# A change to a kernel

A Trainium2 kernel in raw Bass. Each change is traced through the code before it is run; then its result is given, and at the end why.

## The inputs

From the reference program:

~~~python
kernel_name = 'mk_vit_tower_d1_tok_img1024_r4_b50127'
~~~

The reference program's inputs, by name, type and shape:

~~~text
x: float32 [64, 3, 96, 96]
L0_tok_W: float32 [256, 768]
L0_tok_b: float32 [256]
L0_tok_class_token: float32 [1, 1, 256]
L0_tok_pos_embedding: float32 [1, 37, 256]
L0_attn_Wq: float32 [256, 256]
L0_attn_bq: float32 [256]
L0_attn_Wk: float32 [256, 256]
L0_attn_bk: float32 [256]
L0_attn_Wv: float32 [256, 256]
L0_attn_bv: float32 [256]
L0_attn_Wo: float32 [256, 256]
L0_attn_bo: float32 [256]
L0_attn_R: float32 [16, 16]
L0_ffn_rms_w: float32 [256]
L0_ffn_gate_w: float32 [8, 256]
L0_ffn_W1: float32 [8, 256, 1024]
L0_ffn_b1: float32 [8, 1024]
L0_ffn_W2: float32 [8, 1024, 256]
L0_ffn_b2: float32 [8, 256]
~~~

## The kernel

This version passes the check below. Parts that the changes do not touch are left out, as marked.

~~~python
from contextlib import ExitStack
import concourse.bass as bass
from concourse import mybir
F32 = mybir.dt.float32
F32R = mybir.dt.float32r
I32 = mybir.dt.int32
ALU = mybir.AluOpType
ACT = mybir.ActivationFunctionType
AX = mybir.AxisListType
P = 128
IMGS, N = 64, 37
T = IMGS * N
NT = -(-T // P)
D = 256
KD = D // P
PIX = 768
KP = PIX // P
# ... lines 18 to 22 left out
NE, FF = 8, 1024
KF = FF // P
NS = (T + NE * (P - 1)) // P
LN_EPS, RMS_EPS, Z_EPS = 1e-5, 1e-6, 1e-8
KB = 1024
def pipeline(eng, n, skew, body, first=None, by=2):
    lo = first or (skew + 1 + by) // by * by
    hi = n // by * by
    for i in range(lo):
        body(i, i % by)
    with eng.Fori(lo // by, hi // by) as j:
        for u in range(by):
            body(by * j + u, u)
    for i in range(hi, n + skew):
        body(i, i % by)
def inside(i, n):
    return not isinstance(i, int) or 0 <= i < n
def after(eng, sem, count):
# ... lines 41 to 47 stand in the diff
        def at(name, shape, dt, offset):
            return nc.alloc_sbuf_tensor_at(name, shape, dt, offset=offset)
        def sem(name):
            return ctx.enter_context(nc.semaphore(name))
        arena_bytes = 212832
        base = -(-nc.sbuf_base // 32) * 32
        ctx.enter_context(nc.sbuf_tensor("arena", [P, arena_bytes // 4], F32))
        class Region:
            def __init__(self, start, end):
                self.at, self.end = start, end
            def put(self, name, shape, dt):
                size = 4
                for s in shape[1:]:
                    size *= s
                size = -(-size // 32) * 32
                t = at(name, shape, dt, base + self.at)
                self.at += size
                assert self.at <= self.end, (name, self.at, self.end)
                return t
        EB = 4 * (KD * FF + KF * D)
        wff = at("wff", [P, NE, KD * FF + KF * D], F32, base)
        WEMB = KP * D
        WQKV = 3 * KD * D
        top0 = NE * EB
        low = Region(0, 2 * EB)
        wemb_hi = low.put("wemb_hi", [P, KP, D], F32R)
        wemb_lo = low.put("wemb_lo", [P, KP, D], F32R)
        x_raw = [low.put(f"x_raw{p}", [P, KP + 1, P], F32) for p in range(2)]
# ... lines 76 to 84 left out
        w_raw = late1.put("w_raw", [P, WEMB + WQKV + KD * D], F32)
# ... lines 86 to 93 left out
        top = Region(top0, arena_bytes)
        cst = top.put("cst", [P, 5 * P + 2], F32)
        ident, mask = cst[:, 0:P], cst[:, P:2 * P]
        upper, ones = cst[:, 2 * P:3 * P], cst[:, 3 * P:4 * P]
        iota = cst[:, 4 * P:5 * P]
        valid = cst[:, 5 * P:5 * P + 1]
        id1 = top.put("id1", [P, NT], F32)
        small = top.put("small", [P, (3 + 1 + NE) * KD], F32)
        b_c = small[:, 0:3 * KD].rearrange("p (a k) -> p a k", k=KD)
        rms_c = small[:, 3 * KD:4 * KD]
# ... lines 104 to 110 stand in the diff
        bn = [top.put(f"bn{p}", [P, 6], F32) for p in range(2)]
        gidx = top.put("gidx", [P, NS], I32)
        sidx = top.put("sidx", [P, NS], I32)
        slot_score = top.put("slot_score", [P, NS], F32)
        gi = [top.put(f"gi{p}", [P, 1], I32) for p in range(2)]
        si = [top.put(f"si{p}", [P, 1], I32) for p in range(2)]
        spare = top.put("spare", [P, 1], F32)
        e_tile = top.put("e_tile", [P, NS], I32)
        t19_0 = top.put("t19_0", [P, NT], F32)
        t19_1 = top.put("t19_1", [P, NT], F32)
        t19_2 = top.put("t19_2", [P, NT], F32)
# ... lines 122 to 124 left out
        b1_bc = top.put("b1_bc", [P, NE, FF], F32)
        b2_bc = top.put("b2_bc", [P, NE, D], F32)
        work_start = top.at
# ... lines 128 to 151 left out
        oh = [work3.put(f"oh{p}", [P, KD, P], F32R) for p in range(4)]
        ol = [work3.put(f"ol{p}", [P, KD, P], F32R) for p in range(4)]
        work3b = Region(work.at, arena_bytes)
        g_tok = [work3b.put(f"g_tok{p}", [P, D], F32) for p in range(4)]
# ... lines 156 to 162 stand in the diff
        tot = rr.put("tot", [P, NE, NT], F32)
        mx = rr.put("mx", [P, NT], F32)
        t19 = [t19_0, t19_1, t19_2] + [rr.put(f"t19_{i}", [P, NT], F32) for i in range(3, 6)]
        slot_i = rr.put("slot_i", [P, NT], I32)
        st_i = rr.put("st_i", [P, NT], I32)
        sp_i = rr.put("sp_i", [P, NT], I32)
        t8 = [rr.put(f"t8_{i}", [P, NE], F32) for i in range(6)]
        t8i = rr.put("t8i", [P, NE], I32)
        t26 = [rr.put(f"t26_{i}", [P, NS], F32) for i in range(3)]
        cmp26 = rr.put("cmp26", [P, NS, NE], F32)
# ... lines 173 to 208 stand in the diff
        CST = 16 * 5
# ... lines 210 to 233 stand in the diff
            with sp.Fori(1, NT // 2) as j:
                load_x(2 * j, 0)
                load_x(2 * j + 1, 1)
            load_x(NT - 1, (NT - 1) % 2)
            def load_expert(e, done):
                sp.dma_start(wff[:, e, 0:KD * FF].rearrange("p (k f) -> p k f", k=KD),
                             W1[e].rearrange("(k p) f -> p k f", p=P)).then_inc(done, 16)
                sp.dma_start(wff[:, e, KD * FF:].rearrange("p (k d) -> p k d", k=KF),
                             W2[e].rearrange("(k p) d -> p k d", p=P)).then_inc(done, 16)
            sp.wait_ge(S.xn_lo_ready, NT)
            load_expert(0, S.wff_in)
            load_expert(1, S.wff_in)
            sp.wait_ge(S.out_ready, NG)
            for e in range(2, 5):
                load_expert(e, S.wff_in)
# ... lines 249 to 259 stand in the diff
            sp.dma_start(b2_bc[:], b2[None].broadcast_to([P, NE, D])).then_inc(S.bias_in, 16)
        @block.gpsimd
        def _(pool):
            nc.gpsimd.memset(rbd_raw[:], 0.0).then_inc(S.rbd_zero, 1)
            for p in range(2):
                nc.gpsimd.memset(kp[p][:, :, :, N:], 0.0).then_inc(S.zeroed, 1)
# ... lines 266 to 278 stand in the diff
                    after(pool, S.emb_mm if h else S.emb_half, i - 1)
                    ks = slice(h * HB, h * HB + HB)
                    nc.gpsimd.tensor_tensor(x_lo[p][:, ks, :], x_raw[p][:, ks, :], x_hi[p][:, ks, :].bitcast(F32),
                                            ALU.subtract).then_inc(S.x_lo_ready, 1)
            pipeline(pool, NT, 0, body)
            pool.wait_ge(S.xn_lo_ready, NT)
            nc.gpsimd.memset(outT[:, :, T:], 0.0).then_inc(S.tail_zero, 1)
            def low_out(i, p):
                settle(pool, S.oh_ready, i + 1, S.cst_in, CST)
                after(pool, S.wo_mm, i - 3)
# ... lines 289 to 305 stand in the diff
                pool.wait_ge(S.gi_ready, t + 1)
                nc.gpsimd.tensor_tensor(spare[:], spare[:], spare[:], ALU.add)
                nc.gpsimd.indirect_dma_start(
# ... lines 309 to 314 stand in the diff
                pool.wait_ge(S.si_ready, t + 1)
                nc.gpsimd.tensor_tensor(spare[:], spare[:], spare[:], ALU.add)
                nc.gpsimd.indirect_dma_start(
                    out_rows, bass.IndirectOffsetOnAxis(ap=si[p][:, 0:1], axis=0), o_sb[p][:], None,
                    bounds_check=T - 1, oob_is_err=False).then_inc(o_saved[p], 16)
            def body4(t, p):
                if inside(t, NS):
                    gather(t, p)
                if inside(t - 3, NS):
                    scatter(t - 3, 1 - p)
            pipeline(pool, NS, 3, body4)
            pool.wait_ge(S.o_saved0, 16 * (NS // 2))
# ... lines 327 to 335 stand in the diff
                    for h in range(2):
# ... lines 337 to 342 stand in the diff
                    nc.scalar.activation(std[:, p:p + 1], mvt[p][:, 1:2], ACT.Sqrt,
                                         bias=eps_ln[:, 0:1]).then_inc(S.std_ready, 1)
                j = i - 3
                if inside(j, NT):
                    act.wait_ge(S.xhat_T, j + 1)
# ... lines 348 to 354 stand in the diff
                    nc.scalar.mul(r_hi[:], rbd_raw[:], 0.25).then_inc(S.w_hi, 1)
            pipeline(act, NT, 3, body)
            def proj(g, mm, pair, hi, hi_ready, sq, sq_ready, bias_row, free):
                act.wait_ge(mm, g + 1)
# ... lines 359 to 367 left out
            def pairs(g, js):
                for j in js:
                    act.wait_ge(S.pair_T, 4 * g + j + 1)
                    after(act, S.kv_mm, 4 * g + j - 1)
                    nc.scalar.copy(kv_t[j % 2][:], bk(6 + j % 2)).then_inc(S.pair_ready, 1)
            def attend(i, p):
# ... lines 374 to 385 left out
                if inside(g, NG):
                    act.wait_ge(S.fq_mm, g + 1)
                    after(act, S.o_mm, g - 1)
                    nc.scalar.activation(qp[p][:], bank[0][:, :, 0:GC], ACT.Exp).then_inc(S.qp_ready, 1)
# ... lines 390 to 394 left out
            def high_out(i, p):
                if inside(i, NT):
                    after(act, S.wo_mm, i - 3)
                    nc.scalar.copy(oh[p][:], outT[:, :, bass.ds(i * P, P)]).then_inc(S.oh_ready, 1)
                j = i - 2
                if inside(j, NT):
                    act.wait_ge(S.h2_bn, j + 1)
                    nc.scalar.copy(h_tok[:, bass.ds(j, 1), :].rearrange("p a d -> p (a d)"),
                                   bk((p + 2) % 4)[:, 0:D]).then_inc(S.h2_kept, 1)
            act.wait_ge(S.out_ready, NG)
            act.wait_ge(S.tail_zero, 1)
            pipeline(act, NT, 2, high_out, 4, 4)
            act.wait_ge(S.mv_ready, NT)
# ... lines 408 to 444 stand in the diff
                                ALU.add).then_inc(S.tab_sum, 1)
            dve.wait_ge(S.tab_sum, 2)
            dve.wait_ge(S.tab_done, 1)
            V.tensor_copy(tab[0:N, :], tab_raw[0:N, :])
            V.tensor_copy(tab_tmp[64:64 + N, :], tab_raw[64:64 + N, :]).then_inc(S.tab_hi, 1)
            dve.wait_ge(S.tab_hi, 1)
            V.tensor_tensor(tab[64:64 + N, :], tab_raw[64:64 + N, :], tab_tmp[64:64 + N, :].bitcast(F32),
# ... lines 452 to 457 stand in the diff
                    dve.wait_ge(S.emb_mm, j + 1)
                    V.tensor_copy(h_tok[:, bass.ds(j, 1), :].rearrange("p a d -> p (a d)"),
                                  bk(1 - p)[:, 0:D]).then_inc(S.h_ready, 1)
                    V.bn_stats(bn[1 - p][:], bk(1 - p)[:, 0:D]).then_inc(S.bn_done, 1)
# ... lines 462 to 464 left out
                if inside(j, NT):
                    dve.wait_ge(S.std_ready, j + 1)
                    V.reciprocal(rstd[:, p:p + 1], std[:, p:p + 1]).then_inc(S.rstd_ready, 1)
# ... lines 468 to 470 left out
                    V.tensor_scalar(xhat[p][:], h_tok[:, bass.ds(j, 1), :].rearrange("p a d -> p (a d)"),
                                    mvt[p][:, 0:1], rstd[:, p:p + 1],
                                    ALU.subtract, ALU.mult).then_inc(S.xhat_ready, 1)
# ... lines 474 to 496 left out
            def low_part(g, pair, bias_row, hi, hi_ready, other, lo, lo_ready, free):
# ... lines 498 to 500 left out
                for m in range(KD):
                    ins = V.scalar_tensor_tensor(lo[:, m, :], bank[pair][:, m, 0:GC], b_c[:, bias_row, m:m + 1],
                                                 hi[:, m, :].bitcast(F32), ALU.add, ALU.subtract)
                ins.then_inc(lo_ready, 1)
            def mask_kv(g, p, half_i):
                dve.wait_ge(S.kv_mm, 4 * g + 2 * half_i + 2)
                after(dve, S.o_mm, g)
                for u in range(2):
                    ins = V.tensor_tensor(kv_sb[:, half_i, u, :].rearrange("p (a c) -> p a c", a=4),
# ... lines 510 to 512 left out
            def attend(i, p):
# ... lines 514 to 528 left out
                if inside(h, NG):
# ... lines 530 to 532 left out
                    V.tensor_tensor(outT[:, :, bass.ds(h * GC, GC)], bank[2][:, :, 0:GC], s_sb[:],
                                    ALU.mult).then_inc(S.out_ready, 1)
            pipeline(dve, NG, 1, attend, 2)
            def stats(i, p):
                dve.wait_ge(S.wo_mm, i + 1)
                V.bn_stats(bn[p % 2][:], bk(p)[:, 0:D]).then_inc(S.h2_bn, 1)
                settle(dve, S.h2_bn, i + 1, S.cst_in, CST)
                V.bn_aggr(mvt[p % 2][:], bn[p % 2][:]).then_inc(S.h2_mv, 1)
                dve.wait_ge(S.h2_mv, i + 1)
                V.tensor_copy(mv[:, bass.ds(i, 1), :].rearrange("p a s -> p (a s)"), mvt[p % 2][:]).then_inc(S.mv_ready, 1)
            pipeline(dve, NT, 0, stats, by=4)
            steps = [0]
            def step(ins, name=None):
                steps[0] += 1
                ins.then_inc(S.batch, 1)
                dve.wait_ge(S.batch, steps[0])
            dve.wait_ge(S.rt_act, 1)
            step(V.reciprocal(rstd[:], std[:]))
            step(V.tensor_tensor(t19[1][:], rstd[:], rstd[:], ALU.mult))
            V.tensor_tensor(t19[0][:], t19[1][:], mv[:, :, 1], ALU.mult).then_inc(S.rt_pe, 1)
# ... lines 553 to 669 stand in the diff
                return nc.tensor.matmul(o, lhsT, rhs, start=first, stop=last, skip_group_check=True)
            def mm3(o, w, x, first, last):
# ... lines 672 to 679 stand in the diff
                    after(pe, S.bn_done, i - 1)
# ... lines 681 to 690 stand in the diff
                    pe.wait_ge(S.xhat_ready, j + 1)
                    after(pe, S.xn_lo_ready, j - 1)
                    for k in range(KD):
                        ins = nc.tensor.transpose(bk(2 + p)[:, k * P:(k + 1) * P], xhat[p][:, k * P:(k + 1) * P], ident)
# ... lines 695 to 780 left out
            def wo(i, p):
# ... lines 782 to 785 left out
                pe.wait_ge(S.ol_ready, i + 1)
# ... lines 787 to 789 left out
                ins.then_inc(S.wo_mm, 1)
            pe.wait_ge(S.bo_ready, 1)
            pipeline(pe, NT, 0, wo, by=4)
            def gate_tile(i, p):
                if inside(i, NT):
                    pe.wait_ge(S.g_ready, i + 1)
                    after(pe, S.gT_ready, i - 1)
                    for k in range(KD):
                        ins = nc.tensor.transpose(bk(2 + p % 2)[:, k * P:(k + 1) * P], g_tok[p][:, k * P:(k + 1) * P], ident)
                    ins.then_inc(S.gT_mm, 1)
                j = i - 1
# ... lines 801 to 852 stand in the diff
                    pe.wait_ge(S.actT_a, t + 1)
# ... lines 854 to 864 stand in the diff
    from concourse.bass_utils import run_bass_kernel_spmd
    f = np.float32
    def blocks(w):
        k, m = w.shape
# ... lines 869 to 872 left out
    xin = np.zeros((NT, P, KP + 1, P), x.dtype)
# ... lines 874 to 881 left out
    w_all = np.concatenate([blocks(np.asarray(inputs[n]).T) for n in
# ... lines 883 to 885 left out
        np.eye(P, dtype=f), (head[:, None] == head[None, :]).astype(f),
        (np.arange(P)[:, None] < np.arange(P)[None, :]).astype(f), np.ones((P, P), f),
        np.tile(np.arange(P, dtype=f), (P, 1)),
# ... lines 889 to 891 left out
    small = np.concatenate([np.asarray(inputs[n]).reshape(KD, P).T for n in
# ... lines 893 to 908 left out
~~~

## The check

Each version is built for the chip and then run in the instruction-level simulator with its race detector on. The run must end, and the outputs must be finite and agree with the reference within bounds. A version can fail by a data race, a semaphore race, a deadlock, NaN or inf, wrong values, a read of memory that it has not written, or a refusal by the build. The simulator fills memory that was never written with NaN and refuses most reads of bytes that still belong to an earlier tile.

## Change 1, to the kernel above

~~~diff
--- before.py
+++ after.py
@@ -41,7 +41,8 @@
     if not isinstance(count, int) or count > 0:
         eng.wait_ge(sem, count)
 def settle(eng, sem, count, settled, value):
-    eng.wait_ge(settled, value)
+    if not isinstance(count, int):
+        eng.wait_ge(settled, value)
     eng.wait_ge(sem, count)
 def vit_kernel(nc, xin, w_all, Rm, tok_b, cls_tok, pos, small_d, bo, W1, b1, W2, b2, consts, ids, out):
     with ExitStack() as ctx:
@@ -104,7 +105,10 @@
         gate_sb = small[:, 4 * KD:].rearrange("p (k e) -> p k e", k=KD)
         eps_ln = top.put("eps_ln", [P, 1], F32)
         eps_z = top.put("eps_z", [P, 1], F32)
+        gate_rms = top.put("gate_rms", [P, KD, NE], F32)
+        unit = top.put("unit", [P, NE * NT], F32)
         mv = top.put("mv", [P, NT, 2], F32)
+        mr = top.put("mr", [P, NT, 2], F32)
         std = top.put("std", [P, NT], F32)
         rstd = top.put("rstd", [P, NT], F32)
         mvt = [top.put(f"mvt{p}", [P, 2], F32) for p in range(2)]
@@ -156,7 +160,6 @@
         gT = [work3b.put(f"gT{p}", [P, KD, P], F32) for p in range(2)]
         R = NE * NT
         rr = Region(h_start, bias_start)
-        logit = rr.put("logit", [P, NE, NT], F32)
         onehot = rr.put("onehot", [P, NE, NT], F32)
         rt1 = rr.put("rt1", [P, NE, NT], F32)
         rt2 = rr.put("rt2", [P, NE, NT], F32)
@@ -173,36 +176,37 @@
         st_hot = rr.put("st_hot", [P, NT, NS], F32)
         sc_hi = rr.put("sc_hi", [P, NT], F32R)
         payload = rr.put("payload", [P, NT, 3, NS], F32R)
-        sp_hot = [rr.put(f"sp_hot{p}", [P, P], F32R) for p in range(2)]
+        sp_hot = Region(work_start, arena_bytes).put("sp_hot", [P, NT, P], F32R)
         ffn_a, ffn_b = Region(h_start, bias_start), Region(work_start, arena_bytes)
         act_f = [ffn_a.put(f"act_f{p}", [P, FF], F32) for p in range(2)]
         actT = [ffn_a.put(f"actT{p}", [P, KF, P], F32) for p in range(2)]
         h2c = [ffn_a.put(f"h2c{p}", [P, D], F32) for p in range(2)]
         y_sb = ffn_a.put("y_sb", [P, D], F32)
-        row = [ffn_b.put(f"row{p}", [P, 2 * D], F32) for p in range(2)]
+        row = [ffn_b.put(f"row{p}", [P, D + 2], F32) for p in range(2)]
+        x_sb = [ffn_b.put(f"x_sb{p}", [P, D], F32) for p in range(2)]
         xT = [ffn_b.put(f"xT{p}", [P, KD, P], F32) for p in range(2)]
         o_sb = [ffn_b.put(f"o_sb{p}", [P, D], F32) for p in range(2)]
         bank = [ctx.enter_context(nc.psum_tensor(f"bank{i}", [P, 2, 512], F32)) for i in range(4)]
         def bk(i):
             return bank[i // 2][:, i % 2, :]
-        rows_d = nc.dram_tensor("rows_scratch", [NT * P, 2 * D], F32).ap()
+        rows_d = nc.dram_tensor("rows_scratch", [NT * P, D + 2], F32).ap()
         out_rows = out.rearrange("b n d -> (b n) d")
         s = {}
         for name in (
-            "w_in tab_in cst_in zeroed w_emb_hi w_emb_split w_hi w_split tab_sum tab_hi tab_lo tab_done blk_done rbd_zero r_in "
+            "w_in0 w_in1 w_rest_in tab_in cst_in zeroed w_emb_hi w_emb_lo w_hi w_split tab_sum tab_hi tab_lo tab_done blk_done rbd_zero r_in "
             "x_in0 x_in1 x_hi_ready x_lo_ready emb_half emb_mm h_ready bn_done var_ready std_ready rstd_ready xhat_ready "
             "xhat_T xn_hi_ready xn_lo_ready tail_zero bo_hi bo_ready "
             "v_mm q_mm k_mm v_ready q_hi_ready q_lo_ready sq_ready k_hi_ready k_lo_ready sk_ready fq_mm fk_mm "
             "qp_ready kp_ready pair_T pair_ready kv_mm kv_ready z_ready s_mm o_mm s_copied out_ready "
-            "oh_ready ol_ready wo_mm h2_bn h2_mv h2_kept mv_ready batch g_ready g_saved0 g_saved1 g_saved2 g_saved3 h2_saved gT_mm gT_ready logits_mm "
-            "rt rt_act rt_pe hot_ready hot_mm payload_ready table_mm tables "
+            "oh_ready ol_ready wo_mm h2_bn h2_mv h2_kept mv_ready batch mr_ready g_ready h2_saved gate_done gT_mm gT_ready logits_mm "
+            "rt rt_act rt_pe st_hot_ready hot_ready hot_mm payload_ready payload_pool gather_table tables "
             "wff_in bias_in "
-            "gi_ready si_ready row_in0 row_in1 row_copied x_T xT_ready s1_mm pre_act act_ready act_T actT_a actT_b s2_mm y_ready o_ready "
+            "gi_ready si_ready row_in0 row_in1 x_ready row_copied x_T xT_ready s1_mm pre_act act_ready act_T actT_a actT_b s2_mm y_ready o_ready "
             "o_saved0 o_saved1"
         ).split():
             s[name] = sem(name)
         S = type("S", (), s)
-        x_in, g_saved = [S.x_in0, S.x_in1], [S.g_saved0, S.g_saved1, S.g_saved2, S.g_saved3]
+        x_in = [S.x_in0, S.x_in1]
         row_in, o_saved = [S.row_in0, S.row_in1], [S.o_saved0, S.o_saved1]
         block = ctx.enter_context(nc.Block())
         QC = WEMB + WQKV
@@ -210,24 +214,25 @@
         HB = KP // 2
         @block.sync
         def _(sp):
-            sp.dma_start(w_raw[:, 0:WEMB], w_all[:, 0:WEMB]).then_inc(S.w_in, 16)
+            def load_x(i, p):
+                after(sp, S.x_lo_ready, 2 * (i - 1))
+                sp.dma_start(x_raw[p][:], xin[bass.ds(i, 1)].rearrange("a p k t -> (a p) k t")
+                             if not isinstance(i, int) else xin[i]).then_inc(x_in[p], 16)
+            wh = HB * D
+            sp.dma_start(w_raw[:, 0:wh], w_all[:, 0:wh]).then_inc(S.w_in0, 16)
+            load_x(0, 0)
+            sp.dma_start(w_raw[:, wh:WEMB], w_all[:, wh:WEMB]).then_inc(S.w_in1, 16)
             for o in (0, 64):
                 sp.dma_start(tab_raw[o:o + N, :], pos[0]).then_inc(S.tab_in, 16)
                 sp.dma_start(tab_add[o:o + 1, :], cls_tok[0]).then_inc(S.tab_in, 16)
                 sp.dma_start(tab_add[o + 1:o + N, :], tok_b[None, :].broadcast_to([N - 1, D])).then_inc(S.tab_in, 16)
-            def load_x(i, p):
-                after(sp, S.x_lo_ready, 2 * (i - 1))
-                sp.dma_start(x_raw[p][:], xin[bass.ds(i, 1)].rearrange("a p k t -> (a p) k t")
-                             if not isinstance(i, int) else xin[i]).then_inc(x_in[p], 16)
-            load_x(0, 0)
+            load_x(1, 1)
             sp.dma_start(cst[:], consts).then_inc(S.cst_in, 16)
+            sp.dma_start(small[:], small_d).then_inc(S.cst_in, 16)
             sp.dma_start(id1[:], ids).then_inc(S.cst_in, 16)
-            sp.dma_start(small[:], small_d).then_inc(S.cst_in, 16)
             for o in (0, 64):
                 sp.dma_start(bo_raw[o:o + 1, :], bo[None, :]).then_inc(S.cst_in, 16)
-            load_x(1, 1)
-            sp.wait_ge(S.w_in, 16)
-            sp.dma_start(w_raw[:, WEMB:], w_all[:, WEMB:]).then_inc(S.w_in, 16)
+            sp.dma_start(w_raw[:, WEMB:], w_all[:, WEMB:]).then_inc(S.w_rest_in, 16)
             sp.wait_ge(S.rbd_zero, 1)
             for h in range(P // HD):
                 sp.dma_start(rbd_raw[h * HD:(h + 1) * HD, h * HD:(h + 1) * HD], Rm).then_inc(S.r_in, 16)
@@ -249,11 +254,11 @@
             for i in range(0, NT, 4):
                 n = min(4, NT - i)
                 sp.wait_ge(S.h2_kept, i + n)
-                sp.dma_start(rows_d[i * P:(i + n) * P, D:].rearrange("(i p) d -> p i d", p=P),
+                sp.dma_start(rows_d[i * P:(i + n) * P, 0:D].rearrange("(i p) d -> p i d", p=P),
                              h_tok[:, i:i + n, :]).then_inc(S.h2_saved, 16)
-            for e in range(NE):
-                sp.wait_ge(S.g_ready, 2 * e + 2)
-                sp.dma_start(b1_bc[:, e, :], b1[e:e + 1, :].broadcast_to([P, FF])).then_inc(S.bias_in, 16)
+            sp.wait_ge(S.mr_ready, 1)
+            sp.dma_start(rows_d[:, D:].rearrange("(i p) d -> p i d", p=P), mr[:]).then_inc(S.h2_saved, 16)
+            sp.dma_start(b1_bc[:], b1[None].broadcast_to([P, NE, FF])).then_inc(S.bias_in, 16)
             sp.wait_ge(S.ol_ready, NT)
             for e in range(5, NE):
                 load_expert(e, S.wff_in)
@@ -266,13 +271,8 @@
                 nc.gpsimd.memset(vt[p][:, :, :, N:], 0.0).then_inc(S.zeroed, 1)
             nc.gpsimd.memset(eps_ln[:], LN_EPS).then_inc(S.zeroed, 1)
             nc.gpsimd.memset(spare[:], 0.0)
+            nc.gpsimd.memset(unit[:], 1.0)
             nc.gpsimd.memset(eps_z[:], Z_EPS).then_inc(S.zeroed, 1)
-            pool.wait_ge(S.w_in, 16)
-            pool.wait_ge(S.w_emb_hi, 1)
-            nc.gpsimd.tensor_tensor(wemb_lo[:].rearrange("p k d -> p (k d)"), w_raw[:, 0:WEMB],
-                                    wemb_hi[:].rearrange("p k d -> p (k d)").bitcast(F32),
-                                    ALU.subtract).then_inc(S.w_emb_split, 1)
-            pool.wait_ge(S.cst_in, CST)
             def body(i, p):
                 for h in range(2):
                     settle(pool, S.x_hi_ready, 2 * i + h + 1, S.cst_in, CST)
@@ -289,17 +289,14 @@
                 nc.gpsimd.tensor_tensor(ol[p][:], outT[:, :, bass.ds(i * P, P)], oh[p][:].bitcast(F32),
                                         ALU.subtract).then_inc(S.ol_ready, 1)
             pipeline(pool, NT, 0, low_out, by=4)
-            def save_g(i, p):
-                pool.wait_ge(S.g_ready, i + 1)
-                pool.dma_start(rows_d[bass.ds(i * P, P), 0:D], g_tok[p][:]).then_inc(g_saved[p], 16)
-            pipeline(pool, NT, 0, save_g, by=4)
-            pool.wait_ge(S.tables, 1)
-            pool.wait_ge(S.h2_saved, 16 * 5)
-            for p in range(4):
-                pool.wait_ge(g_saved[p], 16 * len(range(p, NT, 4)))
+            pool.wait_ge(S.st_hot_ready, 1)
+            for c, val in ((0, id1[:]), (2, t19_2[:])):
+                nc.gpsimd.tensor_tensor(payload[:, :, c, :], st_hot[:], val[:, :, None].broadcast_to([P, NT, NS]),
+                                        ALU.mult).then_inc(S.payload_pool, 1)
+            pool.wait_ge(S.h2_saved, 16 * 6)
             def gather(t, p):
-                pool.wait_ge(S.tables, 1)
-                after(pool, S.x_T, t - 1)
+                pool.wait_ge(S.gather_table, 1)
+                after(pool, S.x_ready, t - 1)
                 after(pool, S.row_copied, t - 1)
                 after(pool, row_in[p], 16 * (t // 2))
                 nc.gpsimd.tensor_copy(gi[p][:], gidx[:, bass.ds(t, 1)]).then_inc(S.gi_ready, 1)
@@ -309,6 +306,8 @@
                     row[p][:], None, rows_d, bass.IndirectOffsetOnAxis(ap=gi[p][:, 0:1], axis=0)
                 ).then_inc(row_in[p], 16)
             def scatter(t, p):
+                if isinstance(t, int):
+                    pool.wait_ge(S.tables, 1)
                 settle(pool, S.o_ready, t + 1, S.tables, 1)
                 after(pool, o_saved[p], 16 * (t // 2))
                 nc.gpsimd.tensor_copy(si[p][:], sidx[:, bass.ds(t, 1)]).then_inc(S.si_ready, 1)
@@ -327,9 +326,11 @@
             pool.wait_ge(S.o_saved1, 16 * (NS // 2))
         @block.scalar
         def _(act):
-            act.wait_ge(S.w_in, 16)
-            nc.scalar.copy(wemb_hi[:].rearrange("p k d -> p (k d)"), w_raw[:, 0:WEMB]).then_inc(S.w_emb_hi, 1)
-            act.wait_ge(S.zeroed, 6)
+            def w_half(h):
+                act.wait_ge(S.w_in1 if h else S.w_in0, 16)
+                nc.scalar.copy(wemb_hi[:, h * HB:(h + 1) * HB, :].rearrange("p k d -> p (k d)"),
+                               w_raw[:, h * HB * D:(h + 1) * HB * D]).then_inc(S.w_emb_hi, 1)
+            w_half(0)
             def body(i, p):
                 if inside(i, NT):
                     act.wait_ge(x_in[p], 16 * (i // 2 + 1))
@@ -337,6 +338,10 @@
                         after(act, S.emb_mm if h else S.emb_half, i - 1)
                         ks = slice(HB, KP + 1) if h else slice(0, HB)
                         nc.scalar.copy(x_hi[p][:, ks, :], x_raw[p][:, ks, :]).then_inc(S.x_hi_ready, 1)
+                    if isinstance(i, int) and i == 0:
+                        w_half(1)
+                    if isinstance(i, int) and i == 1:
+                        act.wait_ge(S.zeroed, 6)
                 j = i - 2
                 if inside(j, NT):
                     act.wait_ge(S.var_ready, j + 1)
@@ -348,7 +353,7 @@
                     nc.scalar.copy(xn_hi[:, :, bass.ds(j * P, P)],
                                    bk(3 - p)[:, 0:D].rearrange("p (k t) -> p k t", k=KD)).then_inc(S.xn_hi_ready, 1)
                 if isinstance(i, int) and i == 2:
-                    act.wait_ge(S.w_in, 32)
+                    act.wait_ge(S.w_rest_in, 16)
                     nc.scalar.copy(wq_hi[:].rearrange("p a k d -> p (a k d)"), w_raw[:, WEMB:QC]).then_inc(S.w_hi, 1)
                     nc.scalar.copy(wo_hi[:].rearrange("p k d -> p (k d)"), w_raw[:, QC:]).then_inc(S.w_hi, 1)
                     act.wait_ge(S.r_in, 16 * (P // HD))
@@ -408,37 +413,42 @@
             nc.scalar.activation(std[:], mv[:, :, 1], ACT.Sqrt, bias=eps_ln[:, 0:1]).then_inc(S.rt_act, 1)
             act.wait_ge(S.batch, 3)
             nc.scalar.activation(std[:], t19[0][:], ACT.Sqrt).then_inc(S.rt_act, 1)
-            def scale_gT(i, p):
+            def copy_gT(i, p):
                 act.wait_ge(S.gT_mm, i + 1)
                 after(act, S.logits_mm, i - 1)
-                for k in range(KD):
-                    ins = nc.scalar.mul(gT[p][:, k, :], bk(2 + p)[:, k * P:(k + 1) * P], rms_c[:, k:k + 1])
-                ins.then_inc(S.gT_ready, 1)
-            pipeline(act, NT, 0, scale_gT)
-            act.wait_ge(S.rt, 5)
+                nc.scalar.copy(gT[p][:].rearrange("p k t -> p (k t)"), bk(2 + p)[:, 0:D]).then_inc(S.gT_ready, 1)
+            pipeline(act, NT, 0, copy_gT)
+            act.wait_ge(S.rt, 3)
             nc.scalar.activation(rt2[:], rt1[:], ACT.Exp).then_inc(S.rt_act, 1)
-            def body4(t, p):
+            def body4(i, p):
+                t, q = i - 1, 1 - p
                 if inside(t, NS):
                     act.wait_ge(S.x_T, t + 1)
                     after(act, S.s1_mm, t - 1)
                     for k in range(KD):
-                        ins = nc.scalar.mul(xT[p][:, k, :], bk(6)[:, k * P:(k + 1) * P], rms_c[:, k:k + 1])
+                        ins = nc.scalar.mul(xT[q][:, k, :], bk(6)[:, k * P:(k + 1) * P], rms_c[:, k:k + 1])
                     ins.then_inc(S.xT_ready, 1)
-                t = t - 2
+                t = i - 3
                 if inside(t, NS):
                     act.wait_ge(S.act_T, t + 1)
                     after(act, S.s2_mm, t - 1)
-                    nc.scalar.copy(actT[p][:, 0:KF // 2, :].rearrange("p k t -> p (k t)"), bk(4)).then_inc(S.actT_a, 1)
-                t, p = t + 1, 1 - p
+                    nc.scalar.copy(actT[q][:, 0:KF // 2, :].rearrange("p k t -> p (k t)"), bk(4)).then_inc(S.actT_a, 1)
+                t = i - 2
                 if inside(t, NS):
                     act.wait_ge(S.pre_act, t + 1)
                     nc.scalar.activation(act_f[p][:], act_f[p][:], ACT.Silu).then_inc(S.act_ready, 1)
             act.wait_ge(S.tables, 1)
-            pipeline(act, NS, 2, body4)
+            pipeline(act, NS, 3, body4)
         @block.vector
         def _(dve):
             V = nc.vector
             V.memset(tab[:].bitcast(F32), 0.0).then_inc(S.tab_done, 1)
+            for h in range(2):
+                dve.wait_ge(S.w_emb_hi, h + 1)
+                V.tensor_tensor(wemb_lo[:, h * HB:(h + 1) * HB, :].rearrange("p k d -> p (k d)"),
+                                w_raw[:, h * HB * D:(h + 1) * HB * D],
+                                wemb_hi[:, h * HB:(h + 1) * HB, :].rearrange("p k d -> p (k d)").bitcast(F32),
+                                ALU.subtract).then_inc(S.w_emb_lo, 1)
             dve.wait_ge(S.tab_in, 96)
             for o in (0, 64):
                 V.tensor_tensor(tab_raw[o:o + N, :], tab_raw[o:o + N, :], tab_add[o:o + N, :],
@@ -452,6 +462,7 @@
                             ALU.subtract).then_inc(S.tab_done, 1)
             dve.wait_ge(S.cst_in, CST)
             V.tensor_scalar(blk[:], mask, -0.5 / HD, None, ALU.mult).then_inc(S.blk_done, 1)
+            V.tensor_tensor(gate_rms[:], gate_sb, rms_c[:, :, None].broadcast_to([P, KD, NE]), ALU.mult).then_inc(S.gate_done, 1)
             def body(i, p):
                 j = i - 1
                 if inside(j, NT):
@@ -553,117 +564,156 @@
             dve.wait_ge(S.rt_pe, 1)
             step(V.tensor_scalar(t19[0][:], t19[0][:], RMS_EPS, None, ALU.add))
             dve.wait_ge(S.rt_act, 2)
+            V.tensor_copy(mr[:, :, 0], mv[:, :, 0])
             step(V.reciprocal(t19[2][:], std[:]))
-            step(V.tensor_tensor(rstd[:], rstd[:], t19[2][:], ALU.mult))
+            V.tensor_tensor(mr[:, :, 1], rstd[:], t19[2][:], ALU.mult).then_inc(S.mr_ready, 1)
             def norm2(i, p):
                 after(dve, S.gT_mm, i - 3)
-                after(dve, g_saved[p], 16 * (i // 4))
                 V.tensor_scalar(g_tok[p][:], h_tok[:, bass.ds(i, 1), :].rearrange("p a d -> p (a d)"),
-                                mv[:, bass.ds(i, 1), 0], rstd[:, bass.ds(i, 1)],
+                                mr[:, bass.ds(i, 1), 0], mr[:, bass.ds(i, 1), 1],
                                 ALU.subtract, ALU.mult).then_inc(S.g_ready, 1)
             dve.wait_ge(S.h2_kept, NT)
+            dve.wait_ge(S.mr_ready, 1)
             pipeline(dve, NT, 0, norm2, by=4)
             def it(x):
                 return x[:, None, :].broadcast_to([P, NE, NT])
             def ex(x):
                 return x[:, :, None].broadcast_to([P, NE, NT])
             tiles_last = "p e i -> p i e"
-            count = [0]
-            def rstep(ins):
-                count[0] += 1
+            flat = "p e i -> p (e i)"
+            done = {}
+            def r(name, ins):
+                done[name] = len(done) + 1
                 ins.then_inc(S.rt, 1)
-                dve.wait_ge(S.rt, count[0])
+            def need(name):
+                dve.wait_ge(S.rt, done[name])
             dve.wait_ge(S.h2_saved, 16 * 5)
             dve.wait_ge(S.logits_mm, NT)
-            rstep(V.tensor_copy(logit[:].rearrange(tiles_last), bk(4)[:, 0:R].rearrange("p (i e) -> p i e", e=NE)))
-            rstep(V.tensor_reduce(mx[:], logit[:].rearrange(tiles_last), AX.X, ALU.max))
-            rstep(V.tensor_tensor(onehot[:], logit[:], it(mx), ALU.is_equal))
+            logit = bk(4)[:, 0:R]
+            logit_ei = logit.rearrange("p (i e) -> p e i", e=NE)
+            r("max", V.tensor_reduce(mx[:], logit.rearrange("p (i e) -> p i e", e=NE), AX.X, ALU.max))
+            need("max")
+            r("is_max", V.tensor_tensor(onehot[:], logit_ei, it(mx), ALU.is_equal))
+            r("below", V.tensor_tensor(rt1[:], logit_ei, it(mx), ALU.subtract))
             prio = iota[:, NE:0:-1]
-            rstep(V.tensor_tensor(onehot[:], onehot[:], ex(prio), ALU.mult))
-            rstep(V.tensor_tensor(rt1[:], logit[:], it(mx), ALU.subtract))
-            rstep(V.tensor_reduce(t19[0][:], onehot[:].rearrange(tiles_last), AX.X, ALU.max))
-            rstep(V.tensor_tensor(onehot[:], it(t19[0]), ex(prio), ALU.is_equal))
-            rstep(V.tensor_scalar(onehot[:, :, NT - 1], onehot[:, :, NT - 1], valid, None, ALU.mult))
+            need("is_max")
+            r("prio", V.tensor_tensor(onehot[:], onehot[:], ex(prio), ALU.mult))
+            need("prio")
+            r("first", V.tensor_reduce(t19[0][:], onehot[:].rearrange(tiles_last), AX.X, ALU.max))
+            need("first")
+            r("onehot", V.tensor_tensor(onehot[:], it(t19[0]), ex(prio), ALU.is_equal))
+            need("onehot")
+            r("valid", V.tensor_scalar(onehot[:, :, NT - 1], onehot[:, :, NT - 1], valid, None, ALU.mult))
             dve.wait_ge(S.rt_act, 3)
-            rstep(V.tensor_reduce(t19[1][:], rt2[:].rearrange(tiles_last), AX.X, ALU.add))
-            rstep(V.reciprocal(t19[1][:], t19[1][:]))
-            rstep(V.tensor_scalar(t19[1][:, NT - 1:NT], t19[1][:, NT - 1:NT], valid, None, ALU.mult))
-            rstep(V.tensor_copy(sc_hi[:], t19[1][:]))
-            rstep(V.tensor_tensor(t19[2][:], t19[1][:], sc_hi[:].bitcast(F32), ALU.subtract))
+            r("sum", V.tensor_reduce(t19[1][:], rt2[:].rearrange(tiles_last), AX.X, ALU.add))
             dve.wait_ge(S.rt_pe, 2)
-            rstep(V.tensor_copy(tot[:].rearrange("p e i -> p (e i)"), bk(6)[:, 0:R]))
-            rstep(V.memset(rt2[:], 1.0))
-            flat = "p e i -> p (e i)"
-            rstep(V.tensor_tensor_scan(rt1[:].rearrange(flat), rt2[:].rearrange(flat), tot[:].rearrange(flat), 0.0,
-                                       ALU.mult, ALU.add))
-            rstep(V.tensor_tensor(tot[:], rt1[:], tot[:], ALU.subtract))
-            rstep(V.tensor_tensor(t8[0][:], rt1[:, :, NT - 1], tot[:, :, 0], ALU.subtract))
-            rstep(V.tensor_scalar(t8i[:], t8[0][:], float(P - 1), None, ALU.add))
-            rstep(V.tensor_scalar(t8i[:], t8i[:], 7, None, ALU.arith_shift_right))
-            rstep(V.tensor_copy(t8[1][:], t8i[:]))
-            rstep(V.tensor_tensor_scan(t8[2][:], rt2[:, 0, 0:NE], t8[1][:], 0.0, ALU.mult, ALU.add))
-            rstep(V.tensor_tensor(t8[3][:], t8[2][:], t8[1][:], ALU.subtract))
-            rstep(V.scalar_tensor_tensor(t8[4][:], t8[3][:], float(P), tot[:, :, 0], ALU.mult, ALU.subtract))
-            rstep(V.tensor_tensor(rt1[:].rearrange(flat), bk(5)[:, 0:R], tot[:].rearrange(flat), ALU.add))
-            rstep(V.tensor_tensor(rt1[:], rt1[:], ex(t8[4]), ALU.add))
-            rstep(V.tensor_tensor(rt1[:], rt1[:], onehot[:], ALU.mult))
-            rstep(V.tensor_reduce(t19[3][:], rt1[:].rearrange(tiles_last), AX.X, ALU.add))
-            rstep(V.tensor_copy(slot_i[:], t19[3][:]))
-            rstep(V.tensor_scalar(st_i[:], slot_i[:], 7, None, ALU.arith_shift_right))
-            rstep(V.tensor_scalar(sp_i[:], slot_i[:], P - 1, None, ALU.bitwise_and))
-            rstep(V.tensor_copy(t19[4][:], st_i[:]))
-            rstep(V.tensor_copy(t19[5][:], sp_i[:]))
-            rstep(V.tensor_tensor(st_hot[:], iota[:, None, 0:NS].broadcast_to([P, NT, NS]),
-                                  t19[4][:, :, None].broadcast_to([P, NT, NS]), ALU.is_equal))
-            for c, val in enumerate((id1[:], sc_hi[:].bitcast(F32), t19[2][:])):
-                V.tensor_tensor(payload[:, :, c, :], st_hot[:], val[:, :, None].broadcast_to([P, NT, NS]),
-                                ALU.mult).then_inc(S.payload_ready, 1)
-            def hot(i, p):
-                after(dve, S.hot_mm, i - 1)
-                V.tensor_scalar(sp_hot[p][:], iota, t19[5][:, bass.ds(i, 1)], None, ALU.is_equal).then_inc(S.hot_ready, 1)
-            pipeline(dve, NT, 0, hot)
-            rstep(V.tensor_tensor(cmp26[:], iota[:, 0:NS, None].broadcast_to([P, NS, NE]),
-                                  t8[2][:, None, :].broadcast_to([P, NS, NE]), ALU.is_ge))
-            rstep(V.tensor_reduce(t26[0][:], cmp26[:], AX.X, ALU.add))
-            rstep(V.tensor_scalar(e_tile[:], t26[0][:], float(NE - 1), None, ALU.min))
+            r("tot", V.tensor_copy(tot[:].rearrange("p e i -> p (e i)"), bk(6)[:, 0:R]))
+            need("sum")
+            r("score", V.reciprocal(t19[1][:], t19[1][:]))
+            need("tot")
+            r("scan", V.tensor_tensor_scan(rt1[:].rearrange(flat), unit[:], tot[:].rearrange(flat), 0.0,
+                                           ALU.mult, ALU.add))
+            need("score")
+            r("score_valid", V.tensor_scalar(t19[1][:, NT - 1:NT], t19[1][:, NT - 1:NT], valid, None, ALU.mult))
+            need("scan")
+            r("before", V.tensor_tensor(tot[:], rt1[:], tot[:], ALU.subtract))
+            need("score_valid")
+            r("score_hi", V.tensor_copy(sc_hi[:], t19[1][:]))
+            need("before")
+            r("tokens", V.tensor_tensor(t8[0][:], rt1[:, :, NT - 1], tot[:, :, 0], ALU.subtract))
+            r("rank", V.tensor_tensor(rt1[:].rearrange(flat), bk(5)[:, 0:R], tot[:].rearrange(flat), ALU.add))
+            need("tokens")
+            r("round", V.tensor_scalar(t8i[:], t8[0][:], float(P - 1), None, ALU.add))
+            r("score_lo", V.tensor_tensor(t19_2[:], t19[1][:], sc_hi[:].bitcast(F32), ALU.subtract))
+            need("round")
+            r("shift", V.tensor_scalar(t8i[:], t8i[:], 7, None, ALU.arith_shift_right))
+            need("shift")
+            r("tiles", V.tensor_copy(t8[1][:], t8i[:]))
+            need("tiles")
+            r("ends", V.tensor_tensor_scan(t8[2][:], unit[:, 0:NE], t8[1][:], 0.0, ALU.mult, ALU.add))
+            need("ends")
+            r("starts", V.tensor_tensor(t8[3][:], t8[2][:], t8[1][:], ALU.subtract))
+            need("starts")
+            r("offset", V.scalar_tensor_tensor(t8[4][:], t8[3][:], float(P), tot[:, :, 0], ALU.mult, ALU.subtract))
+            need("offset")
+            r("slots", V.tensor_tensor(rt1[:], rt1[:], ex(t8[4]), ALU.add))
+            need("slots")
+            r("own", V.tensor_tensor(rt1[:], rt1[:], onehot[:], ALU.mult))
+            need("own")
+            r("slot", V.tensor_reduce(t19[3][:], rt1[:].rearrange(tiles_last), AX.X, ALU.add))
+            need("slot")
+            r("slot_i", V.tensor_copy(slot_i[:], t19[3][:]))
+            need("slot_i")
+            r("st_i", V.tensor_scalar(st_i[:], slot_i[:], 7, None, ALU.arith_shift_right))
+            r("sp_i", V.tensor_scalar(sp_i[:], slot_i[:], P - 1, None, ALU.bitwise_and))
+            need("st_i")
+            r("st", V.tensor_copy(t19[4][:], st_i[:]))
+            need("sp_i")
+            r("sp", V.tensor_copy(t19[5][:], sp_i[:]))
+            need("st")
+            V.tensor_tensor(st_hot[:], iota[:, None, 0:NS].broadcast_to([P, NT, NS]),
+                            t19[4][:, :, None].broadcast_to([P, NT, NS]), ALU.is_equal).then_inc(S.st_hot_ready, 1)
+            need("sp")
+            for a, b in ((0, NT // 2), (NT // 2, NT)):
+                V.tensor_tensor(sp_hot[:, a:b, :], iota[:, None, :].broadcast_to([P, b - a, P]),
+                                t19[5][:, a:b, None].broadcast_to([P, b - a, P]), ALU.is_equal).then_inc(S.hot_ready, 1)
+                if a == 0:
+                    dve.wait_ge(S.st_hot_ready, 1)
+                    V.tensor_tensor(payload[:, :, 1, :], st_hot[:], sc_hi[:].bitcast(F32)[:, :, None].broadcast_to([P, NT, NS]),
+                                    ALU.mult).then_inc(S.payload_ready, 1)
+            r("passed", V.tensor_tensor(cmp26[:], iota[:, 0:NS, None].broadcast_to([P, NS, NE]),
+                                        t8[2][:, None, :].broadcast_to([P, NS, NE]), ALU.is_ge))
+            need("passed")
+            r("e", V.tensor_reduce(t26[0][:], cmp26[:], AX.X, ALU.add))
+            need("e")
+            r("e_tile", V.tensor_scalar(e_tile[:], t26[0][:], float(NE - 1), None, ALU.min))
             dve.wait_ge(S.hot_mm, NT)
-            rstep(V.tensor_copy(t26[0][:], bk(7)[:, 0:NS]))
-            rstep(V.tensor_scalar(t26[1][:], t26[0][:], -1.0, 0.0, ALU.add, ALU.max))
-            rstep(V.tensor_copy(gidx[:], t26[1][:]))
-            rstep(V.tensor_scalar(t26[1][:], t26[0][:], 0.0, 4096.0, ALU.is_equal, ALU.mult))
-            rstep(V.scalar_tensor_tensor(sidx[:], t26[0][:], -1.0, t26[1][:], ALU.add, ALU.add))
-            rstep(V.tensor_copy(t26[2][:], bk(7)[:, NS:2 * NS]))
+            V.tensor_scalar(gidx[:], bk(7)[:, 0:NS], -1.0, 0.0, ALU.add, ALU.max).then_inc(S.gather_table, 1)
+            r("empty", V.tensor_scalar(t26[1][:], bk(7)[:, 0:NS], 0.0, 4096.0, ALU.is_equal, ALU.mult))
+            r("score_part", V.tensor_copy(t26[2][:], bk(7)[:, NS:2 * NS]))
+            need("empty")
+            r("sidx", V.scalar_tensor_tensor(sidx[:], bk(7)[:, 0:NS], -1.0, t26[1][:], ALU.add, ALU.add))
+            need("score_part")
             V.tensor_tensor(slot_score[:], bk(7)[:, 2 * NS:3 * NS], t26[2][:], ALU.add).then_inc(S.tables, 1)
             def body4(i, p):
-                t = i - 2
+                q = 1 - p
+                t = i - 3
                 if inside(t, NS):
                     dve.wait_ge(S.act_T, t + 1)
                     after(dve, S.s2_mm, t - 1)
-                    V.tensor_copy(actT[p][:, KF // 2:, :].rearrange("p k t -> p (k t)"), bk(5)).then_inc(S.actT_b, 1)
-                t, r = i - 1, 1 - p
+                    V.tensor_copy(actT[q][:, KF // 2:, :].rearrange("p k t -> p (k t)"), bk(5)).then_inc(S.actT_b, 1)
+                t = i - 2
                 if inside(t, NS):
                     e = dve.value_load(e_tile[0:1, bass.ds(t, 1)], min_val=0, max_val=NE - 1)
+                    if isinstance(t, int) and t == 0:
+                        dve.wait_ge(S.bias_in, 32)
                     dve.wait_ge(S.s1_mm, t + 1)
                     after(dve, S.act_T, t - 1)
-                    V.tensor_tensor(act_f[r][:].rearrange("p (a f) -> p a f", a=2), bank[r][:],
+                    V.tensor_tensor(act_f[p][:].rearrange("p (a f) -> p a f", a=2), bank[p][:],
                                     b1_bc[:, bass.ds(e, 1), :].rearrange("p a (b f) -> p (a b) f", b=2),
                                     ALU.add).then_inc(S.pre_act, 1)
-                t = i - 2
+                t = i - 3
                 if inside(t, NS):
                     e = dve.value_load(e_tile[0:1, bass.ds(t, 1)], min_val=0, max_val=NE - 1)
                     dve.wait_ge(S.s2_mm, t + 1)
                     V.tensor_tensor(y_sb[:], bk(7)[:, 0:D], b2_bc[:, bass.ds(e, 1), :].rearrange("p a d -> p (a d)"),
                                     ALU.add).then_inc(S.y_ready, 1)
                     dve.wait_ge(S.y_ready, t + 1)
-                    after(dve, o_saved[p], 16 * (t // 2))
-                    V.scalar_tensor_tensor(o_sb[p][:], y_sb[:], slot_score[:, bass.ds(t, 1)], h2c[p][:],
+                    after(dve, o_saved[q], 16 * (t // 2))
+                    V.scalar_tensor_tensor(o_sb[q][:], y_sb[:], slot_score[:, bass.ds(t, 1)], h2c[q][:],
                                            ALU.mult, ALU.add).then_inc(S.o_ready, 1)
+                t = i - 1
+                if inside(t, NS):
+                    dve.wait_ge(row_in[q], 16 * (t // 2 + 1))
+                    after(dve, S.o_ready, t - 1)
+                    V.tensor_copy(h2c[q][:], row[q][:, 0:D]).then_inc(S.row_copied, 1)
                 if inside(i, NS):
                     dve.wait_ge(row_in[p], 16 * (i // 2 + 1))
-                    after(dve, S.o_ready, i - 1)
-                    V.tensor_copy(h2c[p][:], row[p][:, D:]).then_inc(S.row_copied, 1)
-            dve.wait_ge(S.bias_in, 16 * (NE + 1))
-            pipeline(dve, NS, 2, body4)
+                    after(dve, S.x_T, i - 1)
+                    V.tensor_scalar(x_sb[p][:], row[p][:, 0:D], row[p][:, D:D + 1], row[p][:, D + 1:D + 2],
+                                    ALU.subtract, ALU.mult).then_inc(S.x_ready, 1)
+            dve.wait_ge(S.tables, 1)
+            pipeline(dve, NS, 3, body4)
         @block.tensor
         def _(pe):
             def mm(o, lhsT, rhs, first, last):
@@ -672,8 +722,6 @@
                 mm(o, w[1], x[0], first, False)
                 mm(o, w[0], x[1], False, False)
                 return mm(o, w[0], x[0], False, last)
-            pe.wait_ge(S.w_emb_split, 1)
-            pe.wait_ge(S.tab_done, 2)
             def stage1(i, p):
                 if inside(i, NT):
                     after(pe, S.h_ready, i - 1)
@@ -681,10 +729,14 @@
                     for k in range(KP):
                         if k % HB == 0:
                             pe.wait_ge(S.x_lo_ready, 2 * i + k // HB + 1)
+                            if isinstance(i, int) and i == 0:
+                                pe.wait_ge(S.w_emb_lo, k // HB + 1)
                         ins = mm3(bk(p)[:, 0:D], (x_hi[p][:, k, :], x_lo[p][:, k, :]),
                                   (wemb_hi[:, k, :], wemb_lo[:, k, :]), k == 0, False)
                         if k == HB - 1:
                             ins.then_inc(S.emb_half, 1)
+                    if isinstance(i, int) and i == 0:
+                        pe.wait_ge(S.tab_done, 2)
                     mm(bk(p)[:, 0:D], x_hi[p][:, KP, :], tab[:], False, True).then_inc(S.emb_mm, 1)
                 j = i - 2
                 if inside(j, NT):
@@ -801,52 +853,55 @@
                 if inside(j, NT):
                     pe.wait_ge(S.gT_ready, j + 1)
                     for k in range(KD):
-                        ins = mm(bk(4)[:, bass.ds(j * NE, NE)], gT[(p + 1) % 2][:, k, :], gate_sb[:, k, :], k == 0, k == KD - 1)
+                        ins = mm(bk(4)[:, bass.ds(j * NE, NE)], gT[(p + 1) % 2][:, k, :], gate_rms[:, k, :], k == 0, k == KD - 1)
                     ins.then_inc(S.logits_mm, 1)
             pe.wait_ge(S.out_ready, NG)
+            pe.wait_ge(S.gate_done, 1)
             pipeline(pe, NT, 1, gate_tile, by=4)
-            pe.wait_ge(S.rt, 8)
+            pe.wait_ge(S.rt, 7)
             mm(bk(5)[:, 0:R], upper, onehot[:].rearrange("p e i -> p (e i)"), True, True)
             mm(bk(6)[:, 0:R], ones, onehot[:].rearrange("p e i -> p (e i)"), True, True).then_inc(S.rt_pe, 1)
-            pe.wait_ge(S.payload_ready, 3)
-            def table(i, p):
-                pe.wait_ge(S.hot_ready, i + 1)
-                first = isinstance(i, int) and i == 0
-                last = isinstance(i, int) and i == NT - 1
-                mm(bk(7)[:, 0:3 * NS], sp_hot[p][:], payload[:, bass.ds(i, 1), :, :].rearrange("p a c s -> p (a c s)"),
-                   first, last).then_inc(S.hot_mm, 1)
-            pipeline(pe, NT, 0, table)
+            pe.wait_ge(S.payload_ready, 1)
+            pe.wait_ge(S.payload_pool, 2)
+            for i in range(NT):
+                if i in (0, NT // 2):
+                    pe.wait_ge(S.hot_ready, 1 if i == 0 else 2)
+                mm(bk(7)[:, 0:3 * NS], sp_hot[:, i, :], payload[:, i, :, :].rearrange("p c s -> p (c s)"),
+                   i == 0, i == NT - 1).then_inc(S.hot_mm, 1)
             def x_T(t, p):
-                pe.wait_ge(row_in[p], 16 * (t // 2 + 1))
+                pe.wait_ge(S.x_ready, t + 1)
                 after(pe, S.xT_ready, t)
                 for k in range(KD):
-                    ins = nc.tensor.transpose(bk(6)[:, k * P:(k + 1) * P], row[p][:, k * P:(k + 1) * P], ident)
+                    ins = nc.tensor.transpose(bk(6)[:, k * P:(k + 1) * P], x_sb[p][:, k * P:(k + 1) * P], ident)
                 ins.then_inc(S.x_T, 1)
             def weights(e, start, n):
                 return wff[:, bass.ds(e, 1), start:start + n].rearrange("p a n -> p (a n)")
             def body4(i, p):
-                if inside(i, NS):
-                    x_T(i, p)
-                t = i - 2
+                q = 1 - p
+                if inside(i - 1, NS):
+                    x_T(i - 1, q)
+                t = i - 3
                 if inside(t, NS):
                     pe.wait_ge(S.act_ready, t + 1)
                     after(pe, S.actT_a, t)
                     after(pe, S.actT_b, t)
                     for k in range(KF):
                         ins = nc.tensor.transpose(bk(4 + k // 4)[:, (k % 4) * P:(k % 4 + 1) * P],
-                                                  act_f[p][:, k * P:(k + 1) * P], ident)
+                                                  act_f[q][:, k * P:(k + 1) * P], ident)
                     ins.then_inc(S.act_T, 1)
-                t = i - 1
+                t = i - 2
                 if inside(t, NS):
                     e = pe.value_load(e_tile[0:1, bass.ds(t, 1)], min_val=0, max_val=NE - 1)
+                    if isinstance(t, int) and t == 0:
+                        pe.wait_ge(S.wff_in, 16 * 2 * NE)
                     pe.wait_ge(S.xT_ready, t + 1)
                     after(pe, S.pre_act, t - 1)
                     for f in range(2):
                         for k in range(KD):
-                            ins = mm(bank[1 - p][:, f, :], xT[1 - p][:, k, :], weights(e, k * FF + f * 512, 512),
+                            ins = mm(bank[p][:, f, :], xT[p][:, k, :], weights(e, k * FF + f * 512, 512),
                                      k == 0, k == KD - 1)
                     ins.then_inc(S.s1_mm, 1)
-                t = i - 2
+                t = i - 3
                 if inside(t, NS):
                     e = pe.value_load(e_tile[0:1, bass.ds(t, 1)], min_val=0, max_val=NE - 1)
                     after(pe, S.o_ready, t)
@@ -854,11 +909,10 @@
                     for k in range(KF):
                         if k == KF // 2:
                             pe.wait_ge(S.actT_b, t + 1)
-                        ins = mm(bk(7)[:, 0:D], actT[p][:, k, :], weights(e, KD * FF + k * D, D), k == 0, k == KF - 1)
+                        ins = mm(bk(7)[:, 0:D], actT[q][:, k, :], weights(e, KD * FF + k * D, D), k == 0, k == KF - 1)
                     ins.then_inc(S.s2_mm, 1)
             pe.wait_ge(S.tables, 1)
-            pe.wait_ge(S.wff_in, 16 * 2 * NE)
-            pipeline(pe, NS, 2, body4)
+            pipeline(pe, NS, 3, body4)
 def kernel(**inputs):
     import numpy as np
     import concourse.bacc as bacc
~~~

### Trace

1. Hunks, in order.
- `settle` waits `settled` only for a non-int count.
- New `gate_rms`, `unit`, `mr` in `top`.
- `logit` leaves `rr`; `sp_hot` becomes [P, 19, P] at `work_start`; `row` becomes [P, 258]; new `x_sb`.
- `rows_d` becomes [NT*P, D+2]. Semaphores: `w_in` is split in three, `g_saved*` is dropped, and `mr_ready`, `x_ready`, `gather_table`, `st_hot_ready`, `payload_pool`, `gate_done` are added.
- sync: load order changes; an `mr` DMA on `h2_saved`; one b1 DMA.
- gpsimd: `unit` memset, two payload columns, new gather waits.
- scalar: `w_half`, `copy_gT`, skew 3.
- vector: wemb_lo halves, `gate_rms`, `mr`, rewritten router, skew 3.
- tensor: half waits, unrolled table over bk(7), skew 3.

2. Sizes. NT = 19, NS = (2368 + 1016)//128 = 26. `sp_hot` takes 19*512 = 9728 bytes. `top` grows by 64 + 608 + 160 = 832 bytes. Listed entries of `top` before `work_start` come to about 5120 bytes, then a token area whose length is not printed, then 32768 + 8192 of biases. If that area is the 19456 bytes that `h_tok` needs, 16224 remain of 81760. The ffn_b set needs 2*1056 + 3*2048 = 8256. The largest attention region is left out, so the full total cannot be formed.

3. Weight start. `w_half(0)` waits `w_in0`, `w_half(1)` waits `w_in1` at i = 0. DVE waits `w_emb_hi` 1, 2 and reads the same w_raw half, so the DMA is ordered through ACT. PE at i = 0 waits `w_emb_lo` 1 at k = 0 and 2 at k = 3, matching HB = 3. Could ACT and PE block each other? ACT's i = 0 needs only DMAs, with `after(..., -1)` empty. No cycle. `tab_done` 2 stands before the table matmul. `eps_ln` is first read at i = 2, after `zeroed` 6 (two kp, two vt, two eps) at i = 1.

4. Does `settle` lose an order? DVE waits `cst_in` 80 before its body, and PE's first use of `ident` follows `xhat_ready` from that DVE. Pool waits `cst_in` inside its Fori, ahead of its id1 read. Five DMAs still make 80: cst, small, id1, two bo_raw. Scatter gets an explicit `tables` wait for int t.

5. `unit`: Pool writes it, then the `eps_z` memset increments `zeroed`. Each Pool core serves its partitions in order, so the later completion covers the first memset, and DVE is reached through x_lo_ready, the matmuls and `emb_mm`. Covered. `gate_rms`: written after `cst_in`, PE waits `gate_done` 1.

6. `mr`: column 0 copy, then `step(reciprocal)`, then column 1 with `mr_ready`. The step wait covers column 0. `batch` reaches 3 at the RMS_EPS add, which is what ACT waits for. norm2 waits `mr_ready`; SP also waits it before the DMA from `mr`.

7. The `h2_saved` count. SP runs `for i in range(0, NT, 4)`: i = 0, 4, 8, 12, 16, five DMAs from `h_tok`, each +16, total 80. Then `sp.wait_ge(S.mr_ready, 1)` and a sixth DMA, `.then_inc(S.h2_saved, 16)`, total 96. Pool waits `16 * 6`, the full total. DVE keeps `dve.wait_ge(S.h2_saved, 16 * 5)`. Which increments can meet 80 now? `mr_ready` is raised by DVE before norm2, well before this wait, so the sixth DMA may be issued and in flight by then. Its issue needs `h2_kept` 19 and `mr_ready` only; SP has no wait on `h2_saved` between the fifth and sixth DMA.

8. Is there an order between those DMAs from the queue itself? "DMA: Bandwidth & Descriptors" in the Trainium skill says completion is not FIFO per issuing engine, and that DMAs in flight sharing one semaphore can fill each other's count. The mr DMA moves 152 bytes per partition; the fifth h_tok DMA moves three tiles of 1 KiB per partition. Four h_tok DMAs plus mr's 16 give 64 + 16 = 80 with the fifth unfinished. So the wait can be met by different increments. Other semaphores here show the opposite: `row_in[p]` is waited before its next increment, `tab_in`, `cst_in` and `bias_in` are waited at their totals.

9. Consequence. After the wait DVE writes `mx`, `onehot`, `rt1` in `rr = Region(h_start, bias_start)`. The existing wait on the h_tok saves suggests that this region covers `h_tok`, though h_tok's placement is in left-out lines. Does some other wait before close it? `logits_mm` 19 comes through g_tok, gT and PE; none waits for a DMA save. Pool's 96 comes later, behind `st_hot_ready`. Nothing closes the order.

10. Router counts: max 1, is_max 2, below 3 (ACT waits 3), prio 4, first 5, onehot 6, valid 7 (PE waits 7). sum 8, tot 9, score 10, scan 11, score_valid 12, before 13, score_hi 14, tokens 15, rank 16, round 17, score_lo 18. `need("tokens")` covers score_hi before score_lo reads it. `need("offset")` exceeds 16, so rank is done before slots. Exp's rt1 read ends by `rt_act` 3, before scan overwrites rt1. Each op has at most one tensor input from PSUM.

11. Tables. Pool's payload reads `st_hot` and `t19_2`, both complete before or at `st_hot_ready`. PE waits payload_ready 1, payload_pool 2 and hot_ready 1, then 2 at i = 9. `row` aliases `sp_hot`; the gather waits `gather_table`, which follows `hot_mm` 19. `sp_hot` over g_tok is behind `logits_mm` 19.

12. Skew 3, middle trip i = 10 (p = 0, q = 1). DVE: actT_b tile 7, pre_act 8 from bank[0], output 7 to o_sb[1], h2c[1] tile 9, x_sb[0] tile 10. PE: x_T 9, act_T 7, s1 8, s2 7. ACT: xT 9, actT_a 7, Silu 8. Pool: gather 10, scatter 7; scatter needs o_ready 8, reached before DVE's later parts. At i = 0 only gather and x_sb run; at i = 28 only tile 25 finishes. No cycle. First expert use waits wff_in 256 and bias_in 32.

13. Weighing. The one fault found is the partial wait of 80 on a semaphore that now totals 96, with the sixth increment unordered against it. A detector that judges waits by order meets it on every schedule. The forecast is a semaphore race on `h2_saved`.

Verdict before the run: it fails with a semaphore race (chance of passing: 10 in 100).

### Result

The version failed with a semaphore race.

~~~text
SemaphoreRace: DVE (I-1725) waits for semaphore $168 h2_saved >= 80, which can be met by SP (I-253) (incremented it to 16), SP (I-255) (incremented it to 32), SP (I-257) (incremented it to 48), SP (I-259) (incremented it to 64), SP (I-261) (incremented it to 80) and also by SP (I-255) (incremented it to 32), SP (I-257) (incremented it to 48), SP (I-259) (incremented it to 64), SP (I-261) (incremented it to 80), SP (I-263) (incremented it to 96): on hardware the wait may pass after either.
~~~

## Trying a fix

Steps 7 and 8 found it: DVE's wait for `h2_saved >= 80` (I-1725) can be met by SP's I-255 to I-263, without I-253. The repair must count all six transfers, so DVE waits for 96; Pool already waits for that total.

~~~diff
--- before.py
+++ after.py
@@ -588,5 +588,5 @@
             def need(name):
                 dve.wait_ge(S.rt, done[name])
-            dve.wait_ge(S.h2_saved, 16 * 5)
+            dve.wait_ge(S.h2_saved, 16 * 6)
             dve.wait_ge(S.logits_mm, NT)
             logit = bk(4)[:, 0:R]
~~~

Only six completions can make 96, so no other set of increments meets the wait, and every save of `h_tok` has landed before `rr` is written. The sixth DMA needs `h2_kept` and `mr_ready`, both raised without this wait, so no cycle arises. No space total changes. The remaining risk is a fault after this point in the rewritten router or the skew of 3, hidden until now; the printed counts there agree. Chance of passing: 80 in 100.

The patched version failed with a data race.

~~~text
RaceCondition: Single-core race (core 0)
WRITE(rt1_141) without proper synchronization with prior op READ(rt1_141) which is DVE instruction #326, but this WRITE is only synchronized with DVE instructions through #324.
Prior Instruction I-1753 : DVE TensorTensor wait:S[rt]>=13 out=[dt.float32@t8_0_151_set:[[8, 128], [1, 8]]] in=[dt.float32@rt1_141_set+18:[[152, 128], [19, 8]], dt.float32@tot_143_set:[[152, 128], [19, 8]]] op=AluOpType.subtract  update:S[rt]++1
Current Instruction I-1754 : DVE TensorTensor out=[dt.float32@rt1_141_set:[[152, 128], [1, 152]]] in=[dt.float32@bank2_set+512:[[1024, 128], [1, 152]], dt.float32@tot_143_set:[[152, 128], [1, 152]]] op=AluOpType.add  update:S[rt]++1
~~~

### A second try, on top of the first

The first fault is gone: the check now gets past the wait on `h2_saved` to a fault it hid. I-1753 is "tokens", DVE instruction #326, which reads `rt1[:, :, NT - 1]`. I-1754 is "rank", which overwrites all of `rt1` and carries no wait. The last wait before both is `need("before")`, `rt >= 13`, which reaches only #324; "score_hi" is 14 and "tokens" 15. Change 1 set this off by placing "rank" directly behind "tokens"; the old `rstep` waited after every operation. The repair must have "tokens" finished before "rank" writes, so `need("tokens")` moves in front of "rank". Recounting the other reuses of `rt1`, `tot`, `onehot`, `t19`, `t8` and `t26` in the router finds each behind a wait that covers the earlier access.

~~~diff
--- before.py
+++ after.py
@@ -622,6 +622,6 @@
             need("before")
             r("tokens", V.tensor_tensor(t8[0][:], rt1[:, :, NT - 1], tot[:, :, 0], ALU.subtract))
+            need("tokens")
             r("rank", V.tensor_tensor(rt1[:].rearrange(flat), bk(5)[:, 0:R], tot[:].rearrange(flat), ALU.add))
-            need("tokens")
             r("round", V.tensor_scalar(t8i[:], t8[0][:], float(P - 1), None, ALU.add))
             r("score_lo", V.tensor_tensor(t19_2[:], t19[1][:], sc_hi[:].bitcast(F32), ALU.subtract))
~~~

The wait for `rt >= 15` now stands before "rank", so the read by "tokens" is over before `rt1` is written. "rank" keeps number 16, so the counts 3 and 7 that ACT and PE wait for are untouched, and `need("offset")` still covers it before "slots". DVE waits only for its own earlier instruction, so no deadlock arises. The tables and the pipeline of skew 3 have not yet been reached; their printed waits close on recounting. Chance of passing: 83 in 100.

The patched version passed the check.

The run confirms both patches together; neither was passed alone, and the patched version was not run on a chip. Moving `need("tokens")` cures the second fault and gives up the back-to-back issue of "tokens" and "rank". The wait for 96 cures the first but holds the router for the `mr` save too. "The repair must count all six transfers" is too strong: a separate semaphore for that save, with Pool waiting for both, would keep 80 a full total.

## Why change 1 failed

The first message gives the rule: a wait is sound when no other set of increments can meet it. The DMA page of the Trainium skill agrees, since early engine completions of a later DMA can fill the count. Before the change only five increments existed, so 80 was the total.

A chip may be exposed too: after an early pass DVE writes `mx` and `onehot` in `Region(h_start, bias_start)`. That this lies over `h_tok` is likely from the wait on its saves, but not shown, since its placement is left out; rows still being saved could then be corrupted (not run).

The second message gives another rule: the detector does not take DVE's program order as ordering a write after an earlier read of the same bytes. A wait or an explicit drain that covers the read has to stand before the write. The old kernel had that wait inside `rstep`. Whether a chip would give a wrong value without the moved wait is not shown by these runs.

The trace in hindsight. The forecast was right. Steps 7 and 8 decided it, and both hold. Step 10 has a gap: it checks `rank` against `slots` but not `rank` overwriting `rt1` while `tokens` may still read it, and the run of the first try failed there. So step 13's "The one fault found" was not the only fault. Step 8 offered the fifth save as the missing one; the message's example leaves out the first, by the same arithmetic. Step 9 rested on the left-out placement of `h_tok`, and step 2 on an unprinted token area. The result settles the space total: the kernel was built and reached the race detector, so the `assert` in `Region.put` held for every buffer. The pass of the patched version bears out the rest of the router and the skew of 3 in the simulator. The overlap with `h_tok` stays open.

To carry over. When a change adds a DMA increment to an existing semaphore, list every wait on it: one left at the old total is now partial and can be met by the new DMA, unless something orders that DMA after the wait or after the earlier completions. When it thins out waits on one engine, check each overwrite against the earlier reads as well as each read against the earlier writes.
